# A change to a kernel

A Trainium2 kernel in raw Bass. Each change is traced through the code before it is run; then its result is given, and at the end why.

## The inputs

From the reference program:

~~~python
kernel_name = 'mk_pixart_resid_d1_seqx_r4_a1d9ce'
~~~

The reference program's inputs, by name, type and shape:

~~~text
x: float32 [8, 256, 256]
ctx_1024: float32 [8, 77, 256]
condB_pt: float32 [8]
_lenS2: int32 [8]
L0_xcond_W_a: float32 [256, 256]
L0_xcond_W_c: float32 [256, 512]
L0_ffn_rW1: float32 [128, 256]
L0_ffn_rb1: float32 [128]
L0_ffn_ln_g: float32 [128]
L0_ffn_ln_b: float32 [128]
L0_ffn_rW2: float32 [8, 128]
L0_ffn_rb2: float32 [8]
L0_ffn_qW: float32 [8, 256, 256]
L0_ffn_qb: float32 [8, 256]
L0_ffn_kW: float32 [8, 256, 256]
L0_ffn_kb: float32 [8, 256]
L0_ffn_vW: float32 [8, 256, 256]
L0_ffn_vb: float32 [8, 256]
L0_ffn_oW: float32 [8, 256, 256]
L0_ffn_ob: float32 [8, 256]
~~~

## The kernel

This version passes the check below. Parts that the changes do not touch are left out, as marked.

~~~python
from contextlib import ExitStack
import concourse.bass as bass
from concourse import mybir
ALU = mybir.AluOpType
ACT = mybir.ActivationFunctionType
AX = mybir.AxisListType
F32 = mybir.dt.float32
BF16 = mybir.dt.bfloat16
I32 = mybir.dt.int32
class Step:
    def __init__(self, eng, sem):
        self.eng, self.sem, self.done = eng, sem, 0
    def begin(self, turn, per):
        self.turn, self.per, self.local = turn, per, 0
    def __call__(self, ins, apart=None):
        self.local += 1
        ins.then_inc(self.sem, 1)
        self.eng.wait_ge(self.sem, self.turn * self.per + (self.done + self.local))
        if apart:
            apart(self.eng)
    def end(self, turns):
        assert self.local == self.per, self.local
        self.done += turns * self.per
def pixart_block(nc, x, ctx_e, ctx_t, p_t, src_len, waT, wcT, rw1T, rb1, ln_g, ln_b, rw2T, rb2,
                 qwT, qb, kwT, kb, vwT, vb, owT, ob, out):
    B, S, E = x.shape
    L = ctx_e.shape[1]
    NE = qwT.shape[0]
    R = rw1T.shape[1]
    H = 16
    D = E // H
    P = 128
    TT = S // P
    KT = E // P
    NT = B * TT
    G = 4
    NG = H // G
    V1 = D + 1
    KR = 6 * D
    KM = KR + 2
    SCALE = float(D) ** -0.5
    WINDOW, DEV_POW, NEG, EPS = 16.0, 128.0, 1e9, 1e-5
    assert TT == 2 and KT == 2 and NG == 4 and E == H * D and NE % 2 == 0 and R == P
    NJ = NE // 2
    SLOTS = [(0, 0), (1, 0), (0, 1), (1, 1), (0, 2), (2, 0)]
    with ExitStack() as st:
        def sb(name, shape, dt=F32):
            return st.enter_context(nc.sbuf_tensor(name, shape, dt))
        def psum(name):
            return st.enter_context(nc.psum_tensor(name, [P, 512], F32))
        def sem(name):
            return st.enter_context(nc.semaphore(name))
# ... lines 53 to 55 left out
        ident = sb("ident", [P, P])
# ... lines 57 to 105 left out
        r3 = sb("r3", [P, NT])
        gt = sb("gt", [P, NT, NE])
        gT = sb("gT", [NE, NT, P])
        xs = [sb(f"xs{p}", [P, KT, S]) for p in range(2)]
        wqkv = [sb(f"wqkv{p}", [P, 3, KT, E]) for p in range(2)]
        bqkv = [sb(f"bqkv{p}", [P, 3, E]) for p in range(2)]
        wo = [sb(f"wo{p}", [P, KT, E]) for p in range(2)]
        q32 = sb("q32", [P, TT * H, D])
        k32 = sb("k32", [P, TT * H, D])
        res = sb("res", [P, TT * H, D])
        qpack = sb("qpack", [P, TT * H, KR], BF16)
        kpack = sb("kpack", [P, TT * H, KM], BF16)
        Qp = [sb(f"Qp{p}", [KM, H, S], BF16) for p in range(2)]
        Kp = [sb(f"Kp{p}", [KM, H, S], BF16) for p in range(2)]
        vaug = [sb(f"vaug{p}", [P, TT, H, V1]) for p in range(2)]
        negm = [sb(f"negm{p}", [P, TT, G]) for p in range(2)]
        mhl = [sb(f"mhl{p}", [P, TT, 2 * G], BF16) for p in range(2)]
        mT = [sb(f"mT{p}", [2 * G, S], BF16) for p in range(2)]
        NP_ = 4
        pexp = [sb(f"pexp{n}", [P, TT, S]) for n in range(NP_)]
        oun = sb("oun", [P, NG, S])
        rcp = sb("rcp", [P, TT, H])
        rgt = sb("rgt", [P, TT, H])
        onm = sb("onm", [P, TT, H, D])
        onT = sb("onT", [P, KT, S])
        NS = 3
        S_BANK, BACK = (0, 1, 2, 1), (4, 2, 4, 2)
        psS = [psum(f"psS{n}") for n in range(NS)]
        psT = [psum(f"psT{n}") for n in range(2)]
        psV = psum("psV")
        psM = [psum("psA"), psum("psB")]
        x_in, const_in, bc_in, enc_in = sem("x_in"), sem("const_in"), sem("bc_in"), sem("enc_in")
        w_in, wo_in, mrow_in, stored = sem("w_in"), sem("wo_in"), sem("mrow_in"), sem("stored")
        xs_in = [sem(f"xs_in{p}") for p in range(2)]
# ... lines 140 to 146 left out
        al_made, alT_ps, alT_made = sem("al_made"), sem("alT_ps"), sem("alT_made")
        cx_ps, cx_made, co_ps, tanh_made = sem("cx_ps"), sem("cx_made"), sem("co_ps"), sem("tanh_made")
        rh_ps, rh_made, rhT_ps, rhT_made, lg_ps = (sem("rh_ps"), sem("rh_made"), sem("rhT_ps"),
                                                   sem("rhT_made"), sem("lg_ps"))
        lsub_made, lexp_made, gt_made, gT_ps, gT_made, ob_ps, ob_added = (
            sem("lsub_made"), sem("lexp_made"), sem("gt_made"), sem("gT_ps"), sem("gT_made"),
            sem("ob_ps"), sem("ob_added"))
        xT_kept = sem("xT_kept")
        s_ps, max_made, t_ps, exp_made = sem("s_ps"), sem("max_made"), sem("t_ps"), sem("exp_made")
        pv_ps, oun_made = sem("pv_ps"), sem("oun_made")
        misc_ps = [sem("miscA_ps"), sem("miscB_ps")]
        misc_free = [sem("miscA_free"), sem("miscB_free")]
        mhl_made = sem("mhl_made")
        split_made = sem("split_made")
        ROW = [("v", 0, 0), ("m", 1, 1),
               ("m", 2, 0), ("k", 0, 1), ("q", 0, 0), ("k", 1, 1), ("q", 1, 0),
               ("m", 3, 1), ("k", 2, 0), ("q", 2, 1), ("k", 3, 0), ("q", 3, 1),
               ("m", 0, 0), ("pq", 0, 1), ("pk", 0, 0), ("t1", 0, 1), ("t1", 1, 0), ("t2", 0, 1), ("o", 0, 0)]
        AHEAD = {"pq": 2, "pk": 2, "v": 1, "k": 1, "q": 1}
        BEFORE = ([("pq", 0, -2), ("pk", 0, -2), ("v", 0, -1)]
                  + [(w, g, -1) for g in range(NG) for w in "kq"] + [("pq", 0, -1), ("pk", 0, -1), ("m", 0, -1)])
        bank_of = {(w, g): b for w, g, b in ROW}
        order_of = {(w, g): [e[:2] for e in ROW if e[2] == b].index((w, g)) for w, g, b in ROW}
        per_row = [sum(b == n for _, _, b in ROW) for n in range(2)]
        use_before, used = {}, [0, 0]
        for w, g, row in BEFORE:
            use_before[(w, g, row)] = used[bank_of[(w, g)]]
            used[bank_of[(w, g)]] += 1
        def use(what, g, u):
            row = u - (1 if what == "m" and g == 0 else AHEAD.get(what, 0))
            b = bank_of[(what, g)]
            if isinstance(row, int) and row < 0:
                return b, use_before[(what, g, row)]
            return b, row * per_row[b] + (used[b] + order_of[(what, g)])
        def bank_written(eng, what, g, u):
            b, n = use(what, g, u)
            eng.wait_ge(misc_ps[b], n + 1)
            return psM[b], misc_free[b]
        def open_bank(pe, what, g, u):
            b, n = use(what, g, u)
            if not (isinstance(n, int) and n == 0):
                pe.wait_ge(misc_free[b], n)
            return psM[b], misc_ps[b]
        def emptied(eng, what, g, u):
            b, n = use(what, g, u)
            eng.wait_ge(misc_free[b], n + 1)
        S_AHEAD = [(2, 0), (3, 0), (0, 1), (1, 1)]
        block = st.enter_context(nc.Block())
        carried = [0]
        def apart(eng):
            carried[0] += 1
            c = carried[0] % 8
            if eng.engine == nc.vector.engine:
                eng.memset(carry[:, c:c + 1], 0.0)
            else:
                eng.tensor_tensor(carry[:, 8 + c:9 + c], mhalf[:, 0:1], mhalf[:, 0:1], ALU.mult)
        @block.sync
        def _(sp):
# ... lines 205 to 207 left out
            for dst, src in ((encT, ctx_t.rearrange("(k p) n -> p k n", p=P)),
# ... lines 209 to 213 left out
                             (lnb_b, ln_b.partition_broadcast(P)), (rb2_b, rb2.partition_broadcast(P))):
                sp.dma_start(dst[:], src).then_inc(const_in, 16)
            sp.dma_start(enc[:], ctx_e[0]).then_inc(enc_in, 16)
            with sp.Fori(1, B) as b:
# ... lines 218 to 220 left out
            def load_qkv(p, jo):
                e = 2 * jo + p
                for n, (w, bias) in enumerate(((qwT, qb), (kwT, kb), (vwT, vb))):
                    sp.dma_start(wqkv[p][:, n], w[e].rearrange("(k p) o -> p k o", p=P)).then_inc(w_in, 16)
                    sp.dma_start(bqkv[p][:, n], bias[e].partition_broadcast(P)).then_inc(w_in, 16)
                loads[0] += 6 * 16
                sp.wait_ge(w_in, loads[0])
            def load_o(p, jo):
                sp.dma_start(wo[p][:], owT[2 * jo + p].rearrange("(k p) o -> p k o", p=P)).then_inc(wo_in, 16)
            def load_x(p, b):
                sp.dma_start(xs[p][:], xT[:, b]).then_inc(xs_in[p], 16)
            def send_max(p, g, u):
                emptied(sp, "m", g, u)
                n = 4 * u + g
                if not (isinstance(n, int) and n == 0):
                    sp.wait_ge(mrow_in, 16 * n)
                sp.dma_start(Qp[p][KR:KM, G * g:G * g + G, :], mT[g % 2][:]).then_inc(mrow_in, 16)
# ... lines 238 to 245 left out
            def row(jo, b, p):
                u = 2 * b + (2 * B * jo + p)
                send_max(p, 1, u)
                last = isinstance(b, int) and b == B - 1
                if last and jo + 1 < NJ:
                    load_qkv(p, jo + 1)
                load_x(p, 0 if last else b + 1)
                send_max(p, 2, u)
                send_max(p, 3, u)
                send_max(1 - p, 0, u + 1)
            for jo in range(NJ):
# ... lines 257 to 261 left out
                for p in range(2):
                    row(jo, B - 1, p)
                    if jo + 1 < NJ:
                        bank, n = use("o", 0, 2 * B * (jo + 1) - 2 + p)
                        sp.wait_ge(misc_ps[bank], n + 1)
                        load_o(p, jo + 1)
                        if p == 1:
# ... lines 269 to 272 left out
            for p in range(2):
                sp.wait_ge(xs_in[p], 8 * NE * B + 16)
            sp.wait_ge(mrow_in, 16 * (4 * NE * B + 1))
        @block.gpsimd
        def _(pool):
# ... lines 278 to 280 left out
            own(pool.affine_select(out=ident[:], in_=ident[:], compare_op=ALU.not_equal, fill=1.0, base=0,
                                   pattern=[[-1, P]], channel_multiplier=1))
            pool.tensor_copy(ident_bf[:], ident[:]).then_inc(ident_made, 1)
            pool.iota(idx[:], pattern=[[1, L]], base=0, channel_multiplier=0,
                      allow_small_or_imprecise_dtypes=True).then_inc(iota_made, 1)
            pool.iota(rank[:], pattern=[[-1, NE]], base=NE, channel_multiplier=0,
                      allow_small_or_imprecise_dtypes=True).then_inc(iota_made, 1)
            pool.memset(kpack[:, :, KR:KM], 1.0)
            for p in range(2):
                pool.memset(vaug[p][:, :, :, D:V1], 1.0)
            own(pool.memset(mhalf[:], -0.5))
            own.end(1)
            with pool.Fori(0, B) as b:
                for n in range(3):
                    pool.wait_ge(var_made, 3 * b + (n + 1))
                    pool.tensor_tensor(rstd[:], veps[:], mhalf[:], ALU.pow).then_inc(rstd_made, 1)
                    if n == 1:
                        pool.wait_ge(hnT_made, 2 * b + 2)
                        apart(pool)
                        pool.tensor_copy(xT[:, b], hnT[:]).then_inc(xT_kept, 1)
            def slots(pack, which, m):
                at = [n for n, s in enumerate(SLOTS) if s[which] == m]
                if len(at) == 3 and at[1] - at[0] != at[2] - at[1]:
                    groups = [at[:2], at[2:]]
                else:
                    groups = [at]
                for g in groups:
                    step = D * (g[1] - g[0]) if len(g) > 1 else D
                    v = pack[:, :, D * g[0]:D * g[0] + D] if len(g) == 1 else \
                        pack[:, :, D * g[0]:D * g[0] + step * len(g)].rearrange(
                            "p n (c r) -> p n c r", c=len(g))[:, :, :, 0:D] \
                        if D * g[0] + step * len(g) <= pack.shape[2] else None
                    assert v is not None
                    yield v, len(g)
            def split(x32, pack, which, u, n, steps):
                emptied(pool, ("pq", "pk")[n], 0, u)
                apart(pool)
                last = None
                for m in range(3):
                    first = True
                    for v, k in slots(pack, which, m):
                        src = (x32 if m == 0 else res)[:]
                        if m == 2:
                            lead = pack[:, :, lead_col:lead_col + D]
                            last = pool.tensor_tensor(v, res[:], lead, ALU.subtract)
                        else:
                            if k > 1:
                                src = src.unsqueeze(2).to_broadcast([P, TT * H, k, D])
                            last = pool.tensor_copy(v, src)
                            if first:
                                steps(last, apart)
                                first = False
                    if m < 2:
                        lead_col = D * [i for i, s in enumerate(SLOTS) if s[which] == m][0]
                    if m == 0:
                        steps(pool.tensor_tensor(res[:], x32[:], pack[:, :, lead_col:lead_col + D], ALU.subtract),
                              apart)
                last.then_inc(split_made, 1)
            def unit(u, turn):
                own.begin(turn, 6)
                split(q32, qpack, 1, u, 0, own)
                split(k32, kpack, 0, u, 1, own)
            for u in range(2):
                unit(u, 0)
                own.end(1)
            with pool.Fori(0, NE * B) as i:
                unit(i + 2, i)
            own.end(NE * B)
        @block.tensor
        def _(pe):
            pe.wait_ge(ident_made, 1)
            pe.wait_ge(const_in, 16 * 10)
            half = B * L // 2
            for m in range(KT):
                for c in range(2):
                    for k in range(KT):
                        mm = pe.matmul(psS[0][:, 0:half] if (m, c) == (0, 0) else
                                       [psS[1], psS[2], psT[0]][2 * m + c - 1][:, 0:half],
                                       wa[:, k, m * P:m * P + P], encT[:, k, c * half:c * half + half],
                                       start=(k == 0), stop=(k == KT - 1))
                    mm.then_inc(waenc_ps, 1)
            pe.wait_ge(waenc_made, 4)
            with pe.Fori(0, B) as b:
                def turn(ps):
                    for k in range(KT):
                        for t in range(TT):
                            mm = pe.transpose(ps[:, k * S + t * P:k * S + t * P + P],
                                              hn[:, t, k * P:k * P + P], ident[:])
                    mm.then_inc(hnT_ps, 1)
# ... lines 370 to 413 left out
            for t in range(NT):
                mm = pe.transpose(banks[t // 4][0:NE, (t % 4) * P:(t % 4) * P + P], gt[:, t, :], ident[:])
            mm.then_inc(gT_ps, 1)
            pe.wait_ge(gT_made, 1)
            for b in range(B):
                if b > 1:
                    pe.wait_ge(ob_added, b - 1)
                for t in range(TT):
                    mm = pe.matmul(psM[b % 2][:, t * E:t * E + E], gT[:, TT * b + t, :], obr[:],
                                   start=True, stop=True)
                mm.then_inc(ob_ps, 1)
            pe.wait_ge(ob_added, B)
            def project(what, n, p, u):
                ps, written = open_bank(pe, what, 0, u)
                for t in range(TT):
                    for k in range(KT):
                        mm = pe.matmul(ps[:, t * E:t * E + E], xs[p][:, k, t * P:t * P + P], wqkv[p][:, n, k, :],
                                       start=(k == 0), stop=(k == KT - 1))
                mm.then_inc(written, 1)
            def pack(what, g, u):
                src, rows = (kpack, KM) if what == "k" else (qpack, KR)
                pe.wait_ge(split_made, 2 * u + (2 if what == "k" else 1))
                ps, written = open_bank(pe, what, g, u)
                for h in range(G):
                    for t in range(TT):
                        c = h * S + t * P
                        mm = pe.transpose(ps[:].bitcast(BF16)[0:rows, c:c + P], src[:, t * H + G * g + h, :],
                                          ident_bf[:])
                mm.then_inc(written, 1)
            def turn_max(g, u):
                pe.wait_ge(mhl_made, 4 * u + g + 1)
                ps, written = open_bank(pe, "m", g, u)
                for t in range(TT):
                    mm = pe.transpose(ps[:].bitcast(BF16)[0:2 * G, t * P:t * P + P], mhl[g % 2][:, t, :], ident_bf[:])
                mm.then_inc(written, 1)
            def scores(p, g, j, u):
                h = G * g + j
# ... lines 451 to 461 left out
            def scores_T(p, h, u):
                for k in range(TT):
                    mm = pe.matmul(psT[h % 2][:, k * S:k * S + S], Kp[p][0:KM, h, k * P:k * P + P],
                                   Qp[p][0:KM, h, :], start=True, stop=True)
                mm.then_inc(t_ps, 1)
            def values(p, h, u):
                g, j = h // G, h % G
                if j == 0 and g > 0:
                    pe.wait_ge(oun_made, 4 * u + g)
                pe.wait_ge(exp_made, 16 * u + h + 1)
                for k in range(TT):
                    mm = pe.matmul(psV[32 * j:32 * j + V1, (g % 2) * S:(g % 2) * S + S],
                                   vaug[p][:, k, h, :], pexp[h % NP_][:, k, :],
                                   start=(k == 0), stop=(k == TT - 1))
                if j == G - 1:
                    mm.then_inc(pv_ps, 1)
            pe.wait_ge(xs_in[0], 16)
            project("pq", 0, 0, 0)
            project("pk", 1, 0, 0)
            project("v", 2, 0, 0)
            for g in range(NG):
                pack("k", g, 0)
                pack("q", g, 0)
            pe.wait_ge(xs_in[1], 16)
            project("pq", 0, 1, 1)
            project("pk", 1, 1, 1)
# ... lines 488 to 492 left out
            def row(u, p):
                for g in range(NG):
                    sg, du = S_AHEAD[g]
                    su, spar = u + du, (p + du) % 2
                    pe.wait_ge(mrow_in, 64 * u + 16 * (g + 1))
                    for j in range(G):
                        scores(spar, sg, j, su)
                        h = G * g + j
                        scores_T(p, h, u)
                        if j > 0:
                            values(p, h - 1, u)
                        if j == 1:
                            mg, md = [(1, 0), (2, 0), (3, 0), (0, 1)][g]
                            turn_max(mg, u + md)
                        if j == 2:
                            if g == 0:
                                project("v", 2, 1 - p, u + 1)
                            elif g == 3:
                                pe.wait_ge(xs_in[p], 8 * (u - p) + 32)
                                project("pq", 0, p, u + 2)
                            else:
                                pack("k", 2 * g - 2, u + 1)
                                pack("q", 2 * g - 2, u + 1)
                    if g == 3:
                        project("pk", 1, p, u + 2)
                    elif g > 0:
                        pack("k", 2 * g - 1, u + 1)
                        pack("q", 2 * g - 1, u + 1)
                    values(p, G * g + G - 1, u)
                pe.wait_ge(oun_made, 4 * u + 4)
                for t in range(TT):
                    ps, written = open_bank(pe, "t1", t, u)
                    for g in range(NG):
                        mm = pe.transpose(ps[:, g * P:g * P + P], oun[:, g, t * P:t * P + P], ident[:])
                    mm.then_inc(written, 1)
                emptied(pe, "t1", 0, u)
                emptied(pe, "t1", 1, u)
                ps, written = open_bank(pe, "t2", 0, u)
                for k in range(KT):
                    for t in range(TT):
                        mm = pe.transpose(ps[:, k * S + t * P:k * S + t * P + P],
                                          onm[:, t, k * H // KT:(k + 1) * H // KT, :].rearrange("p h d -> p (h d)"),
                                          ident[:])
                mm.then_inc(written, 1)
                emptied(pe, "t2", 0, u)
                ps, written = open_bank(pe, "o", 0, u)
                for t in range(TT):
                    for k in range(KT):
                        mm = pe.matmul(ps[:, t * E:t * E + E], onT[:, k, t * P:t * P + P], wo[p][:, k, :],
                                       start=(k == 0), stop=(k == KT - 1))
                mm.then_inc(written, 1)
            with pe.Fori(0, NE * B // 2) as i:
                for p in range(2):
                    row(2 * i + p, p)
        @block.scalar
        def _(act):
# ... lines 549 to 551 left out
            for n in range(4):
                act.wait_ge(waenc_ps, n + 1)
                src = [psS[0], psS[1], psS[2], psT[0]][n]
                act.activation(waenc[:, n // 2, (n % 2) * half:(n % 2) * half + half], src[:, 0:half],
                               ACT.Copy).then_inc(waenc_made, 1)
            with act.Fori(0, B) as b:
                act.wait_ge(hnT_ps, 2 * b + 1)
                act.activation(hnT[:].rearrange("p k s -> p (k s)"), psS[0][:], ACT.Copy).then_inc(hnT_made, 1)
                act.wait_ge(smax_made, b + 1)
                for t in range(TT):
# ... lines 562 to 564 left out
                act.wait_ge(alT_ps, b + 1)
                act.activation(alT[:], psS[2][0:L, 0:S], ACT.Copy).then_inc(alT_made, 1)
                act.wait_ge(cx_ps, b + 1)
                act.activation(cxT[:].rearrange("p k s -> p (k s)"), psT[0][:], ACT.Copy).then_inc(cx_made, 1)
                act.wait_ge(co_ps, b + 1)
                act.activation(th[:].rearrange("p k s -> p (k s)"), psT[1][:], ACT.Tanh).then_inc(tanh_made, 1)
                act.wait_ge(hnT_ps, 2 * b + 2)
                act.activation(hnT[:].rearrange("p k s -> p (k s)"), psS[0][:], ACT.Copy).then_inc(hnT_made, 1)
                act.wait_ge(rhT_ps, b + 1)
                act.activation(rhT[:], psS[2][:, 0:S], ACT.Copy).then_inc(rhT_made, 1)
            act.wait_ge(lsub_made, 1)
            act.activation(pr[:], lg[:], ACT.Exp).then_inc(lexp_made, 1)
            act.wait_ge(gT_ps, 1)
            for n in range(4):
                last = act.activation(gT[:, 4 * n:4 * n + 4, :].rearrange("p a b -> p (a b)"),
                                      [psS[0], psS[1], psS[2], psT[0]][n][0:NE, :], ACT.Copy)
            last.then_inc(gT_made, 1)
            def keep_q(p, g, u):
                ps, free = bank_written(act, "q", g, u)
                act.activation(Qp[p][0:KR, G * g:G * g + G, :].rearrange("p h s -> p (h s)"),
                               ps[:].bitcast(BF16)[0:KR, :], ACT.Copy).then_inc(free, 1)
            def keep_max(g, u):
                ps, free = bank_written(act, "m", g, u)
                act.activation(mT[g % 2][:], ps[:].bitcast(BF16)[0:2 * G, 0:S], ACT.Copy).then_inc(free, 1)
            for g in range(NG):
                keep_q(0, g, 0)
            keep_max(0, 0)
            def row(u, p):
                for g in range(NG):
                    for j in range(G):
                        h = G * g + j
                        act.wait_ge(t_ps, 16 * u + h + 1)
                        n = 16 * u + h
                        act.activation(pexp[h % NP_][:].rearrange("p k s -> p (k s)"), psT[h % 2][:],
                                       ACT.Exp, scale=SCALE).then_inc(exp_made, 1)
                        if j == 1:
                            mg, md = [(1, 0), (2, 0), (3, 0), (0, 1)][g]
                            keep_max(mg, u + md)
                        if j == 2 and g in (1, 2):
                            keep_q(1 - p, 2 * g - 2, u + 1)
                    if g in (1, 2):
                        keep_q(1 - p, 2 * g - 1, u + 1)
                    act.wait_ge(pv_ps, 4 * u + g + 1)
                    act.activation(oun[:, g, :], psV[:, (g % 2) * S:(g % 2) * S + S], ACT.Copy).then_inc(oun_made, 1)
                ps, free = bank_written(act, "t2", 0, u)
                act.activation(onT[:].rearrange("p k s -> p (k s)"), ps[:], ACT.Copy).then_inc(free, 1)
            with act.Fori(0, NE * B // 2) as i:
                for p in range(2):
                    row(2 * i + p, p)
        @block.vector
        def _(dve):
            own = Step(dve, dve_step)
            own.begin(0, 8)
            dve.memset(psV[:], 0.0)
            dve.wait_ge(iota_made, 2)
            dve.wait_ge(bc_in, 32)
            own(dve.tensor_scalar(w_start[:], pt[:], -WINDOW, 0.0, ALU.add, ALU.max))
            own(dve.tensor_scalar(w_end[:], pt[:], WINDOW, None, ALU.add))
            own(dve.tensor_copy(len_f[:], len_i[:]))
            own(dve.tensor_tensor(w_end[:], w_end[:], len_f[:], ALU.min))
            idx_b = idx[:].unsqueeze(1).to_broadcast([P, B, L])
            def per_batch(a):
                return a[:].unsqueeze(2).to_broadcast([P, B, L])
# ... lines 628 to 631 left out
            own(dve.tensor_tensor(gauss[:], idx_b, per_batch(pt), ALU.subtract))
            dve.tensor_tensor(gauss[:], gauss[:], gauss[:], ALU.mult).then_inc(gauss_arg, 1)
            own.end(1)
            dve.wait_ge(gauss_made, 1)
            dve.wait_ge(x_in, 16)
            dve.wait_ge(const_in, 160)
            def stats_of(tiles, n, b):
                for t in range(TT):
                    last = dve.bn_stats(stats[:, t, :], tiles[t])
                own(last, apart)
                for t in range(TT):
                    last = dve.bn_aggr(mv[:, t, :], stats[:, t, :])
                own(last)
                dve.tensor_scalar(veps[:], mv[:, :, 1], EPS, None, ALU.add).then_inc(var_made, 1)
                dve.wait_ge(rstd_made, 3 * b + (n + 1))
            def normalise(dst, tiles):
                for t in range(TT):
                    last = dve.tensor_scalar(dst[:, t, :], tiles[t], mv[:, t, 0:1], rstd[:, t:t + 1],
                                             ALU.subtract, ALU.mult)
                return last
            with dve.Fori(0, B) as b:
                own.begin(b, 16)
                tiles = [acc[:, TT * b + t, :] for t in range(TT)]
                stats_of(tiles, 0, b)
                normalise(hn, tiles).then_inc(hn_made, 1)
                dve.wait_ge(score_ps, b + 1)
                kb_ = keep[:, bass.ds(b, 1), :].to_broadcast([P, TT, L])
                fb_ = fill[:, bass.ds(b, 1), :].to_broadcast([P, TT, L])
                own(dve.tensor_tensor(sc[:], psS[1][:, 0:TT * L].rearrange("p (t l) -> p t l", t=TT), kb_, ALU.mult))
                own(dve.tensor_tensor(sc[:], sc[:], fb_, ALU.add))
                dve.tensor_reduce(smx[:], sc[:], AX.X, ALU.max, negate=True).then_inc(smax_made, 1)
                dve.wait_ge(sexp_made, TT * b + TT)
                own(dve.reciprocal(ssum[:], ssum[:]))
                own(dve.tensor_tensor(sc[:], sc[:], ssum[:].unsqueeze(2).to_broadcast([P, TT, L]), ALU.mult))
                dve.tensor_tensor(al[:], sc[:], gauss[:, bass.ds(b, 1), :].to_broadcast([P, TT, L]),
                                  ALU.mult).then_inc(al_made, 1)
                dve.wait_ge(tanh_made, b + 1)
                own(dve.tensor_tensor(acc[:, bass.ds(TT * b, TT), :], acc[:, bass.ds(TT * b, TT), :], th[:], ALU.add),
                    apart)
                stats_of(tiles, 1, b)
                normalise(hn, tiles).then_inc(hn_made, 1)
                dve.wait_ge(rh_ps, b + 1)
                rtiles = [rh[:, t, :] for t in range(TT)]
# ... lines 675 to 679 left out
                own(dve.tensor_tensor(rh[:], rh[:], lnb_b[:].unsqueeze(1).to_broadcast([P, TT, R]), ALU.add))
                dve.tensor_scalar(rh[:], rh[:], 0.0, None, ALU.max).then_inc(rh_made, 1)
                dve.wait_ge(lg_ps, b + 1)
                own(dve.tensor_tensor(lg[:, bass.ds(TT * b, TT), :],
# ... lines 684 to 686 left out
            def per_token(a):
                return a[:].unsqueeze(2).to_broadcast([P, NT, NE])
            rank_b = rank[:].unsqueeze(1).to_broadcast([P, NT, NE])
            own.begin(0, 18)
            own(dve.tensor_reduce(r1[:], lg[:], AX.X, ALU.max))
            dve.tensor_tensor(lg[:], lg[:], per_token(r1), ALU.subtract).then_inc(lsub_made, 1)
            dve.wait_ge(lexp_made, 1)
            own(dve.reduce_sum(r2[:], pr[:], AX.X))
            own(dve.reciprocal(r2[:], r2[:]))
            own(dve.tensor_tensor(pr[:], pr[:], per_token(r2), ALU.mult))
            def pick(src, top, one_hot):
                own(dve.tensor_reduce(top[:], src[:], AX.X, ALU.max))
                own(dve.tensor_tensor(eq[:], src[:], per_token(top), ALU.is_equal))
                own(dve.tensor_tensor(eq[:], eq[:], rank_b, ALU.mult))
                own(dve.tensor_reduce(r3[:], eq[:], AX.X, ALU.max))
                own(dve.tensor_tensor(one_hot[:], eq[:], per_token(r3), ALU.is_equal))
# ... lines 703 to 711 left out
            own(dve.tensor_tensor(oh1[:], oh1[:], pr[:], ALU.mult))
            dve.tensor_tensor(gt[:], oh1[:], per_token(r1), ALU.mult).then_inc(gt_made, 1)
            dve.wait_ge(gt_made, 1)
            own(dve.tensor_copy(gates[:].rearrange("p (e t) -> p t e", e=NE), gt[:]))
            own.end(1)
            for b in range(B):
                dve.wait_ge(ob_ps, b + 1)
                a = acc[:, TT * b:TT * b + TT, :]
                dve.tensor_tensor(a, a, psM[b % 2][:].rearrange("p (t e) -> p t e", t=TT),
                                  ALU.add).then_inc(ob_added, 1)
            def keep_32(what, n, dst, p, u):
                ps, free = bank_written(dve, what, 0, u)
                if not (isinstance(u, int) and u == 0):
                    dve.wait_ge(split_made, 2 * u)
                dve.tensor_tensor(dst[:].rearrange("p (t h) d -> p t (h d)", t=TT),
                                  ps[:].rearrange("p (t e) -> p t e", t=TT),
                                  bqkv[p][:, n, :].unsqueeze(1).to_broadcast([P, TT, E]),
                                  ALU.add).then_inc(free, 1)
            def keep_v(p, u):
                ps, free = bank_written(dve, "v", 0, u)
                dve.tensor_tensor(vaug[p][:, :, :, 0:D], ps[:].rearrange("p (t h d) -> p t h d", t=TT, h=H),
                                  bqkv[p][:, 2, :].rearrange("p (h d) -> p h d", h=H).unsqueeze(1)
                                  .to_broadcast([P, TT, H, D]), ALU.add).then_inc(free, 1)
            def keep_k(p, g, u):
                ps, free = bank_written(dve, "k", g, u)
                dve.tensor_copy(Kp[p][0:KM, G * g:G * g + G, :].rearrange("p h s -> p (h s)"),
                                ps[:].bitcast(BF16)[0:KM, :]).then_inc(free, 1)
            def head_max(g, j, u):
                dve.wait_ge(s_ps, 16 * u + G * g + j + 1)
                dve.tensor_reduce(negm[g % 2][:, :, j], psS[S_BANK[j]][:].rearrange("p (t s) -> p t s", t=TT), AX.X,
                                  ALU.max, negate=True).then_inc(max_made, 1)
            def split_max(g, u):
                dve.wait_ge(max_made, 16 * u + G * g + G)
                own(dve.tensor_copy(mhl[g % 2][:, :, 0:G], negm[g % 2][:]))
                dve.tensor_tensor(mhl[g % 2][:, :, G:2 * G], negm[g % 2][:], mhl[g % 2][:, :, 0:G],
                                  ALU.subtract).then_inc(mhl_made, 1)
            own.begin(0, 2)
            keep_32("pq", 0, q32, 0, 0)
# ... lines 750 to 755 left out
            for g in range(2):
                for j in range(G):
                    head_max(g, j, 0)
                split_max(g, 0)
            own.end(1)
            def row(u, p, e, tile):
                for g in range(NG):
                    sg, du = S_AHEAD[g]
                    for j in range(G):
                        head_max(sg, j, u + du)
                        if j == 2:
                            if g == 0:
                                keep_v(1 - p, u + 1)
                            elif g == 3:
                                keep_32("pq", 0, q32, p, u + 2)
                            else:
                                keep_k(1 - p, 2 * g - 2, u + 1)
                    split_max(sg, u + du)
                    if g == 3:
                        keep_32("pk", 1, k32, p, u + 2)
                    elif g > 0:
                        keep_k(1 - p, 2 * g - 1, u + 1)
                for t in range(TT):
                    ps, free = bank_written(dve, "t1", t, u)
                    heads = ps[:].rearrange("p (h c) -> p h c", h=H)
                    own(dve.reciprocal(rcp[:, t, :], heads[:, :, D]))
                    own(dve.tensor_scalar(rgt[:, t, :], rcp[:, t, :], gates[:, bass.ds(e * NT + tile + t, 1)], None, ALU.mult))
                    dve.tensor_tensor(onm[:, t], heads[:, :, 0:D],
                                      rgt[:, t, :].unsqueeze(2).to_broadcast([P, H, D]), ALU.mult).then_inc(free, 1)
                ps, free = bank_written(dve, "o", 0, u)
                a = acc[:, bass.ds(tile, TT), :]
                dve.tensor_tensor(a, a, ps[:].rearrange("p (t e) -> p t e", t=TT), ALU.add).then_inc(free, 1)
            with dve.Fori(0, NJ) as jo:
                with dve.Fori(0, B) as b:
                    own.begin(jo * B + b, 2 * (NG + 2 * TT))
                    for p in range(2):
                        row(2 * B * jo + 2 * b + p, p, 2 * jo + p, TT * b)
            own.end(NJ * B)
def kernel(**inputs):
    import numpy as np
    import concourse.bacc as bacc
    from concourse.bass_utils import run_bass_kernel_spmd
    def turned(a):
        return np.ascontiguousarray(np.swapaxes(a, -1, -2))
# ... lines 800 to 814 left out
    args = {n: nc.dram_tensor("in_" + n, a.shape, mybir.dt.from_np(a.dtype), kind="ExternalInput").ap()
            for n, a in arrays.items()}
    out = nc.dram_tensor("out_0", i["x"].shape, F32, kind="ExternalOutput").ap()
# ... lines 818 to 821 left out
~~~

## The check

Each version is built for the chip and then run in the instruction-level simulator with its race detector on. The run must end, and the outputs must be finite and agree with the reference within bounds. A version can fail by a data race, a semaphore race, a deadlock, NaN or inf, wrong values, a read of memory that it has not written, or a refusal by the build. The simulator fills memory that was never written with NaN and refuses most reads of bytes that still belong to an earlier tile.

## Change 1, to the kernel above

~~~diff
--- before.py
+++ after.py
@@ -112,7 +112,7 @@
         wo = [sb(f"wo{p}", [P, KT, E]) for p in range(2)]
         q32 = sb("q32", [P, TT * H, D])
         k32 = sb("k32", [P, TT * H, D])
-        res = sb("res", [P, TT * H, D])
+        rest = [sb(f"rest{n}", [P, TT * H, D]) for n in range(2)]
         qpack = sb("qpack", [P, TT * H, KR], BF16)
         kpack = sb("kpack", [P, TT * H, KM], BF16)
         Qp = [sb(f"Qp{p}", [KM, H, S], BF16) for p in range(2)]
@@ -157,11 +157,13 @@
         misc_ps = [sem("miscA_ps"), sem("miscB_ps")]
         misc_free = [sem("miscA_free"), sem("miscB_free")]
         mhl_made = sem("mhl_made")
+        t1_ps, onm_made, t2_ps, onT_made = sem("t1_ps"), sem("onm_made"), sem("t2_ps"), sem("onT_made")
+        hi_made, mid_made, rest_made = sem("hi_made"), sem("mid_made"), sem("rest_made")
         split_made = sem("split_made")
         ROW = [("v", 0, 0), ("m", 1, 1),
                ("m", 2, 0), ("k", 0, 1), ("q", 0, 0), ("k", 1, 1), ("q", 1, 0),
                ("m", 3, 1), ("k", 2, 0), ("q", 2, 1), ("k", 3, 0), ("q", 3, 1),
-               ("m", 0, 0), ("pq", 0, 1), ("pk", 0, 0), ("t1", 0, 1), ("t1", 1, 0), ("t2", 0, 1), ("o", 0, 0)]
+               ("m", 0, 0), ("pq", 0, 1), ("pk", 0, 0), ("o", 0, 1)]
         AHEAD = {"pq": 2, "pk": 2, "v": 1, "k": 1, "q": 1}
         BEFORE = ([("pq", 0, -2), ("pk", 0, -2), ("v", 0, -1)]
                   + [(w, g, -1) for g in range(NG) for w in "kq"] + [("pq", 0, -1), ("pk", 0, -1), ("m", 0, -1)])
@@ -190,6 +192,20 @@
         def emptied(eng, what, g, u):
             b, n = use(what, g, u)
             eng.wait_ge(misc_free[b], n + 1)
+        PACKED = ((q32, qpack, 1), (k32, kpack, 0))
+        def slots(pack, which, m):
+            at = [n for n, s in enumerate(SLOTS) if s[which] == m]
+            runs = [at] if len(at) < 3 or at[1] - at[0] == at[2] - at[1] else [at[:2], at[2:]]
+            views = []
+            for a in runs:
+                width = D * (a[1] - a[0]) if len(a) > 1 else D
+                v = pack[:, :, D * a[0]:D * a[0] + width * len(a)]
+                views.append(v.rearrange("p n (c r) -> p n c r", c=len(a))[:, :, :, 0:D])
+            return views
+        def spread(copy, pack, which, m, src):
+            for v in slots(pack, which, m):
+                last = copy(v, src[:].unsqueeze(2).to_broadcast([P, TT * H, v.shape[2], D]))
+            return last
         S_AHEAD = [(2, 0), (3, 0), (0, 1), (1, 1)]
         block = st.enter_context(nc.Block())
         carried = [0]
@@ -298,54 +314,19 @@
                         pool.wait_ge(hnT_made, 2 * b + 2)
                         apart(pool)
                         pool.tensor_copy(xT[:, b], hnT[:]).then_inc(xT_kept, 1)
-            def slots(pack, which, m):
-                at = [n for n, s in enumerate(SLOTS) if s[which] == m]
-                if len(at) == 3 and at[1] - at[0] != at[2] - at[1]:
-                    groups = [at[:2], at[2:]]
-                else:
-                    groups = [at]
-                for g in groups:
-                    step = D * (g[1] - g[0]) if len(g) > 1 else D
-                    v = pack[:, :, D * g[0]:D * g[0] + D] if len(g) == 1 else \
-                        pack[:, :, D * g[0]:D * g[0] + step * len(g)].rearrange(
-                            "p n (c r) -> p n c r", c=len(g))[:, :, :, 0:D] \
-                        if D * g[0] + step * len(g) <= pack.shape[2] else None
-                    assert v is not None
-                    yield v, len(g)
-            def split(x32, pack, which, u, n, steps):
-                emptied(pool, ("pq", "pk")[n], 0, u)
-                apart(pool)
-                last = None
-                for m in range(3):
-                    first = True
-                    for v, k in slots(pack, which, m):
-                        src = (x32 if m == 0 else res)[:]
-                        if m == 2:
-                            lead = pack[:, :, lead_col:lead_col + D]
-                            last = pool.tensor_tensor(v, res[:], lead, ALU.subtract)
-                        else:
-                            if k > 1:
-                                src = src.unsqueeze(2).to_broadcast([P, TT * H, k, D])
-                            last = pool.tensor_copy(v, src)
-                            if first:
-                                steps(last, apart)
-                                first = False
-                    if m < 2:
-                        lead_col = D * [i for i, s in enumerate(SLOTS) if s[which] == m][0]
-                    if m == 0:
-                        steps(pool.tensor_tensor(res[:], x32[:], pack[:, :, lead_col:lead_col + D], ALU.subtract),
-                              apart)
-                last.then_inc(split_made, 1)
-            def unit(u, turn):
-                own.begin(turn, 6)
-                split(q32, qpack, 1, u, 0, own)
-                split(k32, kpack, 0, u, 1, own)
+            def unit(u):
+                for n, (x32, pack, which) in enumerate(PACKED):
+                    pool.wait_ge(hi_made, 2 * u + n + 1)
+                    pool.tensor_tensor(rest[n][:], x32[:], slots(pack, which, 0)[0][:, :, 0, :],
+                                       ALU.subtract).then_inc(rest_made, 1)
+                for n, (x32, pack, which) in enumerate(PACKED):
+                    pool.wait_ge(mid_made, 2 * u + n + 1)
+                    pool.tensor_tensor(slots(pack, which, 2)[0][:, :, 0, :], rest[n][:],
+                                       slots(pack, which, 1)[0][:, :, 0, :], ALU.subtract).then_inc(split_made, 1)
             for u in range(2):
-                unit(u, 0)
-                own.end(1)
-            with pool.Fori(0, NE * B) as i:
-                unit(i + 2, i)
-            own.end(NE * B)
+                unit(u)
+            with pool.Fori(2, NE * B + 1) as u:
+                unit(u)
         @block.tensor
         def _(pe):
             pe.wait_ge(ident_made, 1)
@@ -423,13 +404,16 @@
                                    start=True, stop=True)
                 mm.then_inc(ob_ps, 1)
             pe.wait_ge(ob_added, B)
-            def project(what, n, p, u):
-                ps, written = open_bank(pe, what, 0, u)
-                for t in range(TT):
+            def project(what, n, p, u, tiles=range(TT)):
+                for t in tiles:
+                    if t == 0:
+                        open_bank(pe, what, 0, u)
+                    b, _ = use(what, 0, u)
                     for k in range(KT):
-                        mm = pe.matmul(ps[:, t * E:t * E + E], xs[p][:, k, t * P:t * P + P], wqkv[p][:, n, k, :],
-                                       start=(k == 0), stop=(k == KT - 1))
-                mm.then_inc(written, 1)
+                        mm = pe.matmul(psM[b][:, t * E:t * E + E], xs[p][:, k, t * P:t * P + P],
+                                       wqkv[p][:, n, k, :], start=(k == 0), stop=(k == KT - 1))
+                    if t == TT - 1:
+                        mm.then_inc(misc_ps[b], 1)
             def pack(what, g, u):
                 src, rows = (kpack, KM) if what == "k" else (qpack, KR)
                 pe.wait_ge(split_made, 2 * u + (2 if what == "k" else 1))
@@ -507,34 +491,30 @@
                         if j == 2:
                             if g == 0:
                                 project("v", 2, 1 - p, u + 1)
-                            elif g == 3:
-                                pe.wait_ge(xs_in[p], 8 * (u - p) + 32)
-                                project("pq", 0, p, u + 2)
-                            else:
+                            elif g < 3:
                                 pack("k", 2 * g - 2, u + 1)
                                 pack("q", 2 * g - 2, u + 1)
-                    if g == 3:
-                        project("pk", 1, p, u + 2)
-                    elif g > 0:
+                    if g in (1, 2):
                         pack("k", 2 * g - 1, u + 1)
                         pack("q", 2 * g - 1, u + 1)
                     values(p, G * g + G - 1, u)
+                pe.wait_ge(xs_in[p], 8 * (u - p) + 32)
+                project("pq", 0, p, u + 2)
                 pe.wait_ge(oun_made, 4 * u + 4)
                 for t in range(TT):
-                    ps, written = open_bank(pe, "t1", t, u)
                     for g in range(NG):
-                        mm = pe.transpose(ps[:, g * P:g * P + P], oun[:, g, t * P:t * P + P], ident[:])
-                    mm.then_inc(written, 1)
-                emptied(pe, "t1", 0, u)
-                emptied(pe, "t1", 1, u)
-                ps, written = open_bank(pe, "t2", 0, u)
+                        mm = pe.transpose(psT[t][:, g * P:g * P + P], oun[:, g, t * P:t * P + P], ident[:])
+                    mm.then_inc(t1_ps, 1)
+                project("pk", 1, p, u + 2, [0])
+                pe.wait_ge(onm_made, 2 * u + 2)
                 for k in range(KT):
                     for t in range(TT):
-                        mm = pe.transpose(ps[:, k * S + t * P:k * S + t * P + P],
+                        mm = pe.transpose(psV[:, k * S + t * P:k * S + t * P + P],
                                           onm[:, t, k * H // KT:(k + 1) * H // KT, :].rearrange("p h d -> p (h d)"),
                                           ident[:])
-                mm.then_inc(written, 1)
-                emptied(pe, "t2", 0, u)
+                mm.then_inc(t2_ps, 1)
+                project("pk", 1, p, u + 2, [1])
+                pe.wait_ge(onT_made, u + 1)
                 ps, written = open_bank(pe, "o", 0, u)
                 for t in range(TT):
                     for k in range(KT):
@@ -586,6 +566,13 @@
             def keep_max(g, u):
                 ps, free = bank_written(act, "m", g, u)
                 act.activation(mT[g % 2][:], ps[:].bitcast(BF16)[0:2 * G, 0:S], ACT.Copy).then_inc(free, 1)
+            def middle(n, u):
+                act.wait_ge(rest_made, 2 * u + n + 1)
+                _, pack, which = PACKED[n]
+                spread(lambda o, i: act.activation(o, i, ACT.Copy), pack, which, 1,
+                       rest[n]).then_inc(mid_made, 1)
+            middle(0, 0)
+            middle(1, 0)
             for g in range(NG):
                 keep_q(0, g, 0)
             keep_max(0, 0)
@@ -600,14 +587,16 @@
                         if j == 1:
                             mg, md = [(1, 0), (2, 0), (3, 0), (0, 1)][g]
                             keep_max(mg, u + md)
+                        if g == 0 and j in (0, 2):
+                            middle(j // 2, u + 1)
                         if j == 2 and g in (1, 2):
                             keep_q(1 - p, 2 * g - 2, u + 1)
                     if g in (1, 2):
                         keep_q(1 - p, 2 * g - 1, u + 1)
                     act.wait_ge(pv_ps, 4 * u + g + 1)
                     act.activation(oun[:, g, :], psV[:, (g % 2) * S:(g % 2) * S + S], ACT.Copy).then_inc(oun_made, 1)
-                ps, free = bank_written(act, "t2", 0, u)
-                act.activation(onT[:].rearrange("p k s -> p (k s)"), ps[:], ACT.Copy).then_inc(free, 1)
+                act.wait_ge(t2_ps, u + 1)
+                act.activation(onT[:].rearrange("p k s -> p (k s)"), psV[:], ACT.Copy).then_inc(onT_made, 1)
             with act.Fori(0, NE * B // 2) as i:
                 for p in range(2):
                     row(2 * i + p, p)
@@ -727,6 +716,9 @@
                                   ps[:].rearrange("p (t e) -> p t e", t=TT),
                                   bqkv[p][:, n, :].unsqueeze(1).to_broadcast([P, TT, E]),
                                   ALU.add).then_inc(free, 1)
+                emptied(dve, what, 0, u)
+                _, pack, which = PACKED[n]
+                spread(dve.tensor_copy, pack, which, 0, dst).then_inc(hi_made, 1)
             def keep_v(p, u):
                 ps, free = bank_written(dve, "v", 0, u)
                 dve.tensor_tensor(vaug[p][:, :, :, 0:D], ps[:].rearrange("p (t h d) -> p t h d", t=TT, h=H),
@@ -766,22 +758,20 @@
                         if j == 2:
                             if g == 0:
                                 keep_v(1 - p, u + 1)
-                            elif g == 3:
-                                keep_32("pq", 0, q32, p, u + 2)
-                            else:
+                            elif g < 3:
                                 keep_k(1 - p, 2 * g - 2, u + 1)
                     split_max(sg, u + du)
-                    if g == 3:
-                        keep_32("pk", 1, k32, p, u + 2)
-                    elif g > 0:
+                    if g in (1, 2):
                         keep_k(1 - p, 2 * g - 1, u + 1)
-                for t in range(TT):
-                    ps, free = bank_written(dve, "t1", t, u)
-                    heads = ps[:].rearrange("p (h c) -> p h c", h=H)
+                keep_32("pq", 0, q32, p, u + 2)
+                for t in range(TT):
+                    dve.wait_ge(t1_ps, 2 * u + t + 1)
+                    heads = psT[t][:].rearrange("p (h c) -> p h c", h=H)
                     own(dve.reciprocal(rcp[:, t, :], heads[:, :, D]))
                     own(dve.tensor_scalar(rgt[:, t, :], rcp[:, t, :], gates[:, bass.ds(e * NT + tile + t, 1)], None, ALU.mult))
                     dve.tensor_tensor(onm[:, t], heads[:, :, 0:D],
-                                      rgt[:, t, :].unsqueeze(2).to_broadcast([P, H, D]), ALU.mult).then_inc(free, 1)
+                                      rgt[:, t, :].unsqueeze(2).to_broadcast([P, H, D]), ALU.mult).then_inc(onm_made, 1)
+                keep_32("pk", 1, k32, p, u + 2)
                 ps, free = bank_written(dve, "o", 0, u)
                 a = acc[:, bass.ds(tile, TT), :]
                 dve.tensor_tensor(a, a, ps[:].rearrange("p (t e) -> p t e", t=TT), ALU.add).then_inc(free, 1)
~~~

### Trace

1. Hunks in order.
- `res` becomes `rest[0..1]`, each [P, 32, 16] F32.
- Seven semaphores are added. `ROW` loses `t1` and `t2`, and `o` moves to bank 1.
- `PACKED`, `slots` and `spread` become shared helpers.
- Pool's `split` becomes `unit`: two subtractions into `rest[n]`, then two low-part subtractions. The loop is now `Fori(2, NE * B + 1)`.
- PE: `project` takes `tiles`. The pq and pk projections move to the row's end; t1 goes into `psT[t]` and t2 into `psV`.
- ACT gains `middle`; the onT copy reads `psV`.
- DVE: `keep_32` gains a self-wait and the high-part copies. pq and pk move after the group loop, and t1 reads `psT[t]`.

2. Does `ROW` still match PE's issue order per bank? One PE row issues m1(b1), v(b0), m2(b0), k0(b1), q0(b0), k1(b1), q1(b0), m3(b1), k2(b0), q2(b1), k3(b0), q3(b1), m0(b0), pq(b1), pk(b0), o(b1). Bank 0 sees v, m2, q0, q1, k2, k3, m0, pk. Bank 1 sees m1, k0, k1, m3, q2, q3, pq, o. Those are the `ROW` entries filtered by bank, eight each. `BEFORE` names neither t1 nor t2. Numbering agrees.

3. Do the slot views stay inside the packs? For k (`which` 0), part 0 is at [0,2,4]: one run, width 2D, ending at 6D = KR. Part 1 is at [1,3], covering D to 5D; part 2 is at [5]. For q, part 0 is at [0,1,5], with gaps 1 and 4, so runs [0,1] and [5]; part 1 is at [2,3], part 2 at [4]. With one slot, `c=1` gives a third dimension of 1. `[0][:, :, 0, :]` is the lead slot each time. Every column below KR has a writer: DVE for part 0, ACT for part 1, Pool for part 2. The ones in KR:KM remain Pool's memset, ahead of `split_made` in Pool's stream. Operands are SBUF with at most three free dimensions, legal for ACT, DVE and Pool.

4. Does DVE read `dst` before it lands? The add carries `.then_inc(free, 1)`, and `emptied(dve, what, 0, u)` waits for `n + 1`. Could another engine's increment meet that count? PE opens use n+1 only after `pe.wait_ge(misc_free[b], n)`, so increments on one bank are serial and the (n+1)-th is this add. This is the completion wait the Trainium skill's VectorE page demands for a same-engine read after write.

5. Split counts, unit 0: DVE raises `hi_made` to 1 and 2. Pool waits 1 and 2, raising `rest_made` to 1 and 2. ACT's added `middle(0, 0)` and `middle(1, 0)` wait 1 and 2 and raise `mid_made`; Pool then raises `split_made` to 1 (q) and 2 (k), as `pack` expects. ACT runs these before `keep_q`, so PE's first `pack` can proceed. For q the high part takes two copies with the increment on the second; ScalarE, VectorE and GpSimdE queues are strict FIFO per the skill's PSUM page, and the first copy lies ahead of it.
Middle unit 5: hi(5) comes at the end of DVE row 3, and ACT's middles run in row 4, group 0, waiting 11 and 12. PE packs it in row 4, groups 1 and 2.

6. Is Pool's loop one trip short? It now ends at u = NE·B, where it formerly ended at NE·B+1. ACT's last `middle` is u+1 = NE·B, so Pool's last mid wait is met. PE's last pack is also unit NE·B. DVE's last `keep_32` is for NE·B+1 and waits `split_made` 2(NE·B+1), exactly what units 0 to NE·B supply. The shorter range is required by the design and sufficient.

7. Overwrites of shared buffers.
- `q32` and `k32`: DVE waits `split_made` 2u, so Pool has finished reading unit u−1, including its read of the high slots.
- Packs: DVE writes high parts of u+2 only after `misc_ps` for that projection, issued by PE after all packs of u+1. MATMULs complete in program order per the skill's TensorE page, so the transposes have read. ACT and Pool writes inherit this through hi and rest.
- `rest[n]`: Pool rewrites it only after the prior unit's `mid_made` waits, so ACT has read. Pool's own reread follows `mid_made`, itself after `rest_made`; that also covers the GpSimd core warning.

8. `psT` as t1 bank. Last readers are the exps of heads 14 and 15; `values` has waited `exp_made` up to 16u+16 on PE beforehand. `oun_made` 4u+4 covers the operand. DVE reads `psT[0]` after `t1_ps` 2u+1 while PE may write `psT[1]`, another bank. Next row's `scores_T` writes `psT[0]`: PE already passed `pe.wait_ge(onm_made, 2 * u + 2)`. No collision there.

9. `psV` as t2 bank. ACT's group 3 copy is behind `oun_made` 4u+4, passed by PE. Four 128-column transposes fill all 512 columns. ACT copies after `t2_ps` u+1; PE waits `onT_made` u+1 before `o`, and so before the next row's `values`. Does losing the initial zeros hurt? Partitions 17 to 31 of each quadrant now hold finite leftovers from `onm`; they reach `oun` and the transpose, land in columns 17 to 31 of each head, and DVE reads only columns 0 to D. Each `values` group starts with `start=(k == 0)`, which clears its quadrant's bits, so nothing adds onto the transpose.

10. Split pk projection. `[0]` opens bank 0 and `[1]` raises `misc_ps`. Between them PE touches only `psV`, and no other user can own bank 0. The second `start` clears bits, not data, and tile 0's columns are finished. `xs[p]` arrives by the wait before pq and is reloaded only after m1 of row u+2.

11. Deadlock at the row's end? PE pq needs q3 emptied by ACT. DVE pq needs `split_made` 2u+4, fed by ACT's group 0 middles and Pool. PE t1 needs ACT's oun; DVE t1 follows its pq. PE pk[0] needs m0 emptied by ACT in group 3. PE t2 needs `onm_made`, ACT onT follows, PE pk[1] precedes the onT wait; DVE pk then o. ACT's `middle(1, u+1)` in the next row needs DVE's pk, which depends on PE and on prior ACT and Pool work. No cycle among the printed lines. `own` counts stay NG + 2·TT per DVE row; Pool's `own` ends before the unit code.

12. `load_qkv` still follows m1 of row u; v of u and `keep_v` lie in row u−1, while pq and pk of u lie in row u−2. `wo` waits on `use("o", …)`, which follows the new bank. Parts of `kernel` and `scores` are left out; nothing is inferred from them. `rest` adds 2 KiB per partition, a small growth.

13. Nothing closes badly. The riskiest new access is t2 into `psV`, closed by `pe.wait_ge(oun_made, 4 * u + 4)` before it and `pe.wait_ge(onT_made, u + 1)` after it. The forecast is that the version will pass.

Verdict before the run: it passes the check (chance of passing: 88 in 100).

### Result

The version passed the check.

## Why change 1 passed

A near version deadlocked:

~~~text
DeadlockException: Deadlock detected!
simulate(): machine quiescent with 7 timeline(s) still parked — deadlock:
  The program has branches, so an instruction said to be still to come may never run.
  Core 0: PL is stuck at I-848 (TensorTensor, kernel.py:324): mid_made (Sem163) is 130 and must be >= 131. Everything found on this core that adds to it has run; ACT I-2090 (Activation, kernel.py:572) is the last in program order.
  Core 0: ACT is stuck at I-2857 (EventSemaphore): barrier_Pool_Activation_PE_DVE_SP_release (Sem97) is 0 and must be >= 1. PL I-2866 (EventSemaphore) would add 4, but comes 7 instructions after I-848, where PL is stuck.
[cut]
~~~

From that version to this one:

~~~diff
--- before.py
+++ after.py
@@ -326,5 +326,5 @@
             for u in range(2):
                 unit(u)
-            with pool.Fori(2, NE * B + 2) as u:
+            with pool.Fori(2, NE * B + 1) as u:
                 unit(u)
         @block.tensor
~~~

The easiest place to break was Pool's trip count, because the second subtraction of `unit` now waits on ACT.

ACT calls `middle(0, 0)`, `middle(1, 0)`, then `middle(j // 2, u + 1)` in each row, so it covers units 0 to NE·B, two increments each. Pool runs units 0 and 1, then `pool.Fori(2, NE * B + 1)`, which ends at the same unit NE·B.

DVE's last `keep_32` calls are for unit NE·B+1. They wait for `split_made` 2(NE·B+1), exactly what Pool's units 0 to NE·B supply.

In the near version, `NE * B + 2` adds unit NE·B+1. DVE does raise `hi_made` for it, so the first subtractions run; the second then executes `pool.wait_ge(mid_made, 2 * u + n + 1)`. The message shows `mid_made` at 130 with 131 needed, and says everything found that adds to it has run. 131 is 2·65+1, so u is 65 and NE·B is 64; ACT's 65 units give 130. ACT itself sits in the closing barrier, behind Pool.

The deciding rule comes from code and message: every wait needs an increment that some engine still issues. The passing run is the simulator's; a chip run is not run.

The trace in hindsight. Step 6 decided it: it matched Pool's last unit, NE·B, with ACT's last `middle` and with the 2(NE·B+1) that DVE's last `keep_32` needs. The near version's 130 against 131 confirms that count with NE·B = 64. Step 5's values for unit 5 recount to 11 and 12, and step 7's split counts hold.

Step 11 found no cycle only among the printed lines, and step 12 named the parts left out; the pass settles both for the simulator. Step 5 rests the two high-part copies under one increment on strict FIFO, which speaks of queue order; the pass does not settle completion order on a chip.

To carry over. When a change splits one engine's work into a chain across engines and alters a loop bound, count the first and last unit on each engine in the chain, and check that every wait in the last trip has an increment that is still issued.
